# A change to a kernel

A Trainium2 kernel in raw Bass. Each change is traced through the code before it is run; then its result is given, and at the end why.

## The inputs

From the reference program:

~~~python
kernel_name = 'mk_xattn_ffn_d1_seqx_r4_6cc75c'
~~~

The reference program's inputs, by name, type and shape:

~~~text
x: float32 [4, 512, 512]
ctx_2048: float32 [4, 1601, 512]
L0_xattn_q_w: float32 [512, 512]
L0_xattn_q_b: float32 [512]
L0_xattn_k_w: float32 [512, 512]
L0_xattn_k_b: float32 [512]
L0_xattn_v_w: float32 [512, 512]
L0_xattn_v_b: float32 [512]
L0_xattn_k_img_w: float32 [512, 512]
L0_xattn_k_img_b: float32 [512]
L0_xattn_v_img_w: float32 [512, 512]
L0_xattn_v_img_b: float32 [512]
L0_xattn_o_w: float32 [512, 512]
L0_xattn_o_b: float32 [512]
L0_xattn_norm_q_w: float32 [512]
L0_xattn_norm_k_w: float32 [512]
L0_xattn_norm_k_img_w: float32 [512]
L0_ffn_router_w: float32 [32, 512]
L0_ffn_e_bias: float32 [32]
L0_ffn_W_gate: float32 [32, 512, 256]
L0_ffn_W_up: float32 [32, 512, 256]
L0_ffn_W_down: float32 [32, 256, 512]
L0_ffn_shared_gate: float32 [512, 512]
L0_ffn_shared_up: float32 [512, 512]
L0_ffn_shared_down: float32 [512, 512]
~~~

## The kernel

This version passes the check below. Parts that the changes do not touch are left out, as marked.

~~~python
from contextlib import ExitStack
import numpy as np
import concourse.bass as bass
from concourse import mybir
ALU = mybir.AluOpType
ACT = mybir.ActivationFunctionType
F32 = mybir.dt.float32
F16 = mybir.dt.float16
U32 = mybir.dt.uint32
P = 128
BASE = 16512
B, L, D = 4, 512, 512
T = B * L
NC = D // P
HEADS, HD = 16, 32
NG = HEADS // 4
TXT, IMG = 1344, 257
KT = 13
# ... lines 19 to 22 left out
QT = L // P
WS = 256.0
# ... lines 25 to 35 left out
STEPS = NG * KT
# ... lines 37 to 42 stand in the diff
TURN_SLOT = [10, 12, 14, 15]
E, TOPK, CAP, I = 32, 4, 80, 256
GRP, TOPG = 8, 3
NT = T // P
I2 = 512
NI = I2 // P
TROW = D + E
DUMMY = P
BIG = 1000.0
RING = 8
GATHERS = 4
RSCALE = 2.5
WQ, WK, WV, WKI, WVI, WO = range(6)
OB, KB, KW, QB, QW = 0, 1, 3, 5, 6
SG, SU, SD = range(3)
class Memory:
    def __init__(self, nc):
# ... lines 60 to 69 left out
        self.sel = at("sel", 172 * KB_, [P, NG, 2, P], F32)
        self.mxrow = at("mxrow", 176 * KB_, [P, NG, L], F16)
        self.vec = at("vec", 180 * KB_, [P, 7, D], F32)
        self.raw = at("raw", 194 * KB_, [P, 2, D], F32)
        self.hl0 = at("hl0", 198 * KB_, [P, 2, D], F16)
        self.rcp = at("rcp", 200 * KB_, [P, L], F32)
        self.ident = at("ident", 202 * KB_, [P, P], F16)
        self.ones = at("ones", 202 * KB_ + 256, [P, 3, NG, HD], F32)
# ... lines 78 to 80 left out
        self.chk = at("chk", 205 * KB_ + 512, [P, 2, B], F32)
# ... lines 82 to 89 left out
        self.x2t = [at(f"x2t{i}", o * KB_, [P, QT, 2, NC, P], F16) for i, o in enumerate((48, 56, 64, 76))]
        self.x1_last = at("x1_last", 8 * KB_, [P, QT, D], F32)
# ... lines 92 to 97 left out
        self.gt = [at(f"gt{i}", 44 * KB_ + 512 * i, [P, NT, GRP], F32) for i in range(6)]
        self.ex = at("ex", 16 * KB_, [P, D], F32)
        self.rc = at("rc", 18 * KB_, [P, D], F32)
        self.m16 = at("m16", 20 * KB_, [P, NT, E], F16)
        self.c16 = at("c16", 21 * KB_, [P, NT, E], F16)
        self.pv16 = at("pv16", 22 * KB_, [P, NT, E], F16)
        self.rwt = at("rwt", 23 * KB_, [P, 2, NC * E], F16)
        self.rraw = at("rraw", 23 * KB_ + 512, [P, NC * E], F32)
        self.gidx = at("gidx", 47 * KB_, [P, NT, 8], U32)
        self.top8 = at("top8", 47 * KB_ + 512, [P, NT, 8], F32)
        self.identf = at("identf", 206 * KB_, [P, P], F32)
        self.before = at("before", 206 * KB_ + 512, [P, P], F16)
        self.ones16 = at("ones16", 206 * KB_ + 768, [P, P], F16)
        self.io32 = at("io32", 198 * KB_, [P, E], F32)
        self.ebias = at("ebias", 198 * KB_ + 128, [P, E], F32)
        self.ia = at("ia", 198 * KB_ + 256, [CAP, E], F32)
        self.ib = at("ib", 198 * KB_ + 384, [CAP, E], F32)
        self.idx = at("idx", 198 * KB_ + 512, [CAP, E], U32)
        self.wsum = at("wsum", 198 * KB_ + 640, [P, NT], F32)
        self.tok = at("tok", 198 * KB_ + 704, [P, NT], F16)
        self.io8 = at("io8", 198 * KB_ + 736, [P, GRP], F32)
# ... lines 119 to 122 left out
        self.xgt = [at(f"xgt{i}", 124 * KB_ + 512 + 1280 * i, [P, NC, CAP], F32) for i in range(2)]
        self.ht = [at(f"ht{i}", 127 * KB_ + 640 * i, [P, 2, CAP], F32) for i in range(2)]
# ... lines 125 to 131 stand in the diff
        wts, keys, vals, quer, attn, nums, work = (
            m.wts, m.keys, m.vals, m.quer, m.attn, m.nums, m.work)
        sel, mxrow, vec, raw, hl0, rcp, ident = (
            m.sel, m.mxrow, m.vec, m.raw, m.hl0, m.rcp, m.ident)
# ... lines 136 to 142 stand in the diff
        def halves(at):
# ... lines 144 to 152 left out
        junk = work[:, 18 * D:19 * D]
# ... lines 154 to 176 left out
        NUM, DEN, TURN, XTURN = 6, 7, 4, 5
# ... lines 178 to 184 left out
        s_st = [event("s_st0"), event("s_st1")]
        s_i0, s_z0, s_const, s_zero = event("s_i0"), event("s_z0"), event("s_const"), event("s_zero")
# ... lines 187 to 196 left out
        a_sc, a_exp, a_av, a_img = event("a_sc"), event("a_exp"), event("a_av"), event("a_img")
        a_sum, a_den, a_ni, a_nt = event("a_sum"), event("a_den"), event("a_ni"), event("a_nt")
        a_rcp, a_sel = event("a_rcp"), event("a_sel")
# ... lines 200 to 203 left out
                                             event("n_out"))
# ... lines 205 to 210 stand in the diff
        block = ctx.enter_context(nc.Block())
        def upto(eng, sem, n):
            if n > 0:
                eng.wait_ge(sem, n)
# ... lines 215 to 220 left out
        def gn(bb, g):
            return bb * NG + g + 1
        def step(bb, s):
            return bb * STEPS + s + 1
# ... lines 225 to 231 stand in the diff
            return bb * ((KT + 1) // 2 if k % 2 == 0 else KT // 2) + k // 2 + 1
        def passes(p):
            return [(p * B + b, b) for b in range(B)]
# ... lines 235 to 237 left out
        def _(sp):
# ... lines 239 to 251 left out
            def residual(q, b, j):
                if j >= 2:
                    sp.wait_ge(n_norm, xn(q, j - 2))
                upto(sp, s_st[j % 2], 16 * ((q * QT + j) // 2))
                sp.dma_start(xres[j % 2], d["x"][b * L + j * P:b * L + (j + 1) * P, :]).then_inc(s_xres[j % 2], 16)
            def store(q, b, j):
                sp.wait_ge(o_out, xn(q, j))
                sp.dma_start(x1_dram[b * L + j * P:b * L + (j + 1) * P, :], xres[j % 2]).then_inc(s_st[j % 2], 16)
            def store_norm(q, b, j):
                sp.wait_ge(n_norm, xn(q, j))
                sp.dma_start(table[b * L + j * P:b * L + (j + 1) * P, 0:D], xn2[j % 2]).then_inc(s_tab[j % 2], 16)
# ... lines 263 to 268 stand in the diff
                load_weight(WVI)
# ... lines 270 to 319 left out
                bb, b = passes(p)[-1]
                sp.wait_ge(k_mm, slot(bb, SLOTS - 1))
# ... lines 322 to 335 stand in the diff
            pool.memset(ident[:, :], 0.0).then_inc(s_i0, 1)
            pool.wait_ge(s_i0, 1)
            pool.affine_select(out=ident[:, :], in_=ident[:, :], pattern=[[-1, P]], compare_op=ALU.not_equal, fill=1.0,
                               base=0, channel_multiplier=1).then_inc(s_const, 1)
            pool.memset(mhalf, -0.5).then_inc(s_const, 1)
# ... lines 341 to 367 left out
            def one_pass(p):
                for bb, b in passes(p):
                    for i in range(SLOTS):
# ... lines 371 to 373 left out
                        if b > 0 and i in O_SLOT:
# ... lines 375 to 380 stand in the diff
                one_pass(1)
            pool.end_ifs()
        @block.scalar
        def _(act):
# ... lines 385 to 416 left out
            def norm_high(q, j):
                act.wait_ge(n_norm, xn(q, j))
                upto(act, n_turn, xn(q, j) - 2)
                act.copy(xs2[j % 2][:, 0, :], xn2[j % 2]).then_inc(n_hi, 1)
            def norm_store(q, j):
                act.wait_ge(n_turn, xn(q, j))
                upto(act, s_x2[j % 2], 16 * ((q * QT + j) // 2))
                act.copy(x2st[j % 2], ps[:, 7 - j % 2, :].bitcast(F16)).then_inc(n_out, 1)
            def project(p, bb, b):
# ... lines 426 to 433 stand in the diff
                    if i >= 1:
# ... lines 435 to 480 left out
            def one_pass(p):
                for bb, b in passes(p):
# ... lines 483 to 487 left out
                    if p == 1:
# ... lines 489 to 494 stand in the diff
            act.end_ifs()
        @block.vector
        def _(dve):
# ... lines 498 to 570 left out
            def out_low(q, g):
                dve.wait_ge(a_hi, gn(q, g))
                dve.tensor_tensor(attn[:, g, 1, :], nums[:, g, 0, :], attn[:, g, 0, :], ALU.subtract).then_inc(a_lo, 1)
            def out_rows(q, j):
                dve.wait_ge(o_mm, xn(q, j))
                dve.wait_ge(o_bias, xn(q, j))
                dve.scalar_tensor_tensor(xres[j % 2], ps[:, 6 + j % 2, :], 1.0 / WS, xres[j % 2], ALU.mult,
                                         ALU.add).then_inc(o_out, 1)
# ... lines 579 to 582 left out
            def out_norm(q, j):
                dve.wait_ge(n_rs, xn(q, j))
                upto(dve, s_tab[j % 2], 16 * ((q * QT + j) // 2))
                dve.tensor_scalar(xn2[j % 2], xres[j % 2], mvn[j % 2][:, 0:1], rsn[j % 2], ALU.subtract,
                                  ALU.mult).then_inc(n_norm, 1)
            def norm_low(q, j):
                dve.wait_ge(n_hi, xn(q, j))
                dve.tensor_tensor(xs2[j % 2][:, 1, :], xn2[j % 2], xs2[j % 2][:, 0, :], ALU.subtract).then_inc(n_lo, 1)
# ... lines 591 to 648 left out
            def sums_and_results(p, bb, b):
                fl = lambda t: t.rearrange("p h q -> p (h q)")
                for g in range(NG):
# ... lines 652 to 657 left out
                    for n in range(4, KT):
                        s = s0 + n
                        dve.wait_ge(a_exp, unit(bb, 2 * s + 1))
                        cur = fl(prob[:, s % PROBS, :, :])
# ... lines 662 to 667 stand in the diff
                            dve.tensor_tensor(acc, fl(prob[:, (s - 1) % PROBS, :, :]), cur, ALU.add).then_inc(a_sum, 1)
                        else:
                            dve.wait_ge(a_sum, added(bb, g, n - 5))
                            dve.tensor_tensor(acc, acc, cur, ALU.add).then_inc(a_sum, 1)
# ... lines 672 to 678 left out
                dve.wait_ge(a_den, (bb + 1) * NG)
# ... lines 680 to 686 stand in the diff
                for g in range(NG):
                    for h in range(4):
                        for t in range(QT):
                            k = (g * 4 + h) * QT + t
                            bank = 4 * (k % 2)
# ... lines 692 to 743 left out
        def _(pe):
# ... lines 745 to 893 left out
            def attention(bb, b, p):
# ... lines 895 to 949 left out
                def weighted(s):
# ... lines 951 to 966 left out
                    elif n == 3:
                        pe.wait_ge(a_ni, gn(bb, g))
                        numerators(s, P, True, False).then_inc(a_av, 1)
# ... lines 970 to 975 stand in the diff
                            at = (n - 6) * P
                            mm = text_part(g - 1, at, at + P)
                            if n == 9:
                                mm.then_inc(a_den, 1)
                scores(0)
                scores(1)
                for s in range(STEPS):
                    if s + 2 < STEPS:
                        scores(s + 2)
                    weighted(s)
# ... lines 986 to 993 stand in the diff
# ... lines 994 to 996 left out
            pe.wait_ge(s_const, 4)
# ... lines 998 to 1006 left out
def lay_attention(inputs):
# ... lines 1008 to 1018 left out
    return {
        "x": np.asarray(inputs["x"]).reshape(T, D), "ctx": c, "w6": w6, "mark": mark,
        "kb": a["k_b"], "kw": a["norm_k_w"], "vb": a["v_b"].reshape(NG, P).T, "kib": a["k_img_b"],
# ... lines 1022 to 1028 stand in the diff
        wts, vec, nums, attn, sel, rcp, ident, small = m.wts, m.vec, m.nums, m.attn, m.sel, m.rcp, m.ident, m.small
        swt, x2t, hs, oneh, ioS, rt, gt = m.swt, m.x2t, m.hs, m.oneh, m.ioS, m.rt, m.gt
        ex, rc, m16, c16, pv16, rwt, rraw, gidx, top8 = (
            m.ex, m.rc, m.m16, m.c16, m.pv16, m.rwt, m.rraw, m.gidx, m.top8)
        identf, before, ones16, io32, ebias, ia, ib, idx = (
            m.identf, m.before, m.ones16, m.io32, m.ebias, m.ia, m.ib, m.idx)
# ... lines 1035 to 1041 stand in the diff
        spare = nums[:, :, :, :].rearrange("p g s q -> p (g s) q")
        xn = [spare[:, j, :] for j in range(QT)]
# ... lines 1044 to 1052 stand in the diff
        s_sc = event("s_sc")
# ... lines 1054 to 1060 stand in the diff
        e_m16, e_pos, e_oh, e_ar, e_wv, e_idx = (event(n) for n in (
            "e_m16", "e_pos", "e_oh", "e_ar", "e_wv", "e_idx"))
        e_a2 = event("e_a2")
        f_gu, f_e, f_t, f_h, f_hi, f_lo = (event(n) for n in ("f_gu", "f_e", "f_t", "f_h", "f_hi", "f_lo"))
        f_dn, f_ac = event("f_dn"), event("f_ac")
        m_xt, m_xc, m_gu, m_e, m_h, m_ht, m_hc, m_y, m_yf = (event(n) for n in (
            "m_xt", "m_xc", "m_gu", "m_e", "m_h", "m_ht", "m_hc", "m_y", "m_yf"))
        block = ctx.enter_context(nc.Block())
        def upto(eng, sem, n):
# ... lines 1070 to 1076 stand in the diff
            return (32 * k, 6) if k < 4 else (0, 7)
# ... lines 1078 to 1097 stand in the diff
                sp.dma_start(table[(LB + j) * P:(LB + j + 1) * P, 0:D], xn[j]).then_inc(s_tab, 16)
            def load_rows(k):
                upto(sp, s_o, 16 * QT * k)
                sp.dma_start(x1b[:, :, :], x1_dram[k * L:(k + 1) * L, :].rearrange("(j p) n -> p j n", p=P)).then_inc(
                    s_xl, 16)
            def results(k):
                for q in range(QT):
                    j = k * QT + q
                    sp.wait_ge(f_ac, j + 1)
                    sp.dma_start(out[j * P:(j + 1) * P, :], (x1b if k < B - 1 else x1t)[:, q, :]).then_inc(s_o, 16)
# ... lines 1108 to 1119 stand in the diff
            sp.wait_ge(e_ar, 1)
            sp.dma_start(ia[:, :], arow_sb.rearrange("a (s e) -> a s e", e=E)).then_inc(s_ia, 16)
# ... lines 1122 to 1128 left out
        def _(pool):
# ... lines 1130 to 1133 left out
            pool.memset(c16[:, 0, :], 0.0).then_inc(c, 1)
# ... lines 1135 to 1137 left out
            pool.affine_select(out=before[:, :], in_=before[:, :], pattern=[[1, P]], compare_op=ALU.is_gt, fill=0.0,
# ... lines 1139 to 1147 stand in the diff
                pool.tensor_scalar(var, mv[j][:, 1:2], 1.0, 1e-5, ALU.mult, ALU.add).then_inc(s_i0, 1)
# ... lines 1149 to 1151 left out
            pool.iota(ioS[:, :, :], [[1, CAP], [0, E]], base=0, channel_multiplier=0, allow_small_or_imprecise_dtypes=True).then_inc(c, 1)
# ... lines 1153 to 1174 left out
        def _(act):
# ... lines 1176 to 1178 left out
            def gate_tanh(n):
                act.wait_ge(f_gu, n + 1)
                upto(act, f_t, n)
                act.activation(ex[:, :], ps[:, n % 2, :], ACT.Tanh, scale=0.5 / WS).then_inc(f_e, 1)
            def gate_high(n):
                act.wait_ge(f_h, n + 1)
                if n % NI == 0:
                    upto(act, f_dn, n)
                act.copy(hs[:, 0, n % NI, :], rc[:, :]).then_inc(f_hi, 1)
            def norm_high(j):
                act.wait_ge(n_norm, j + 1)
                act.copy(xs[j][:, 0, :], xn[j]).then_inc(n_hi, 1)
            def norm_store(j):
                act.wait_ge(n_turn, j + 1)
                act.copy(x2t[B - 1][:, j, :, :, :].rearrange("p a c k -> p (a c k)"),
                         ps[:, TURN_BANK[j], :].bitcast(F16)).then_inc(n_out, 1)
# ... lines 1195 to 1221 stand in the diff
                act.wait_ge(m_gu, n + 1)
                upto(act, m_h, n)
                act.activation(eg[:, :], ps[0:CAP, 7 if n % 2 == 0 else 0, 0:I], ACT.Tanh, scale=0.5).then_inc(m_e, 1)
# ... lines 1225 to 1240 left out
        def _(dve):
            count = [0]
            def chain(ins):
                count[0] += 1
                ins.then_inc(link, 1)
                dve.wait_ge(link, count[0])
# ... lines 1247 to 1253 stand in the diff
                dve.wait_ge(link, count[0])
                dve.wait_ge(t_mt, g + 1)
                dve.scalar_tensor_tensor(nums[:, g, 0, :], nums[:, g, 1, :], vbias[:, g:g + 1], nums[:, g, 0, :],
                                         ALU.add, ALU.add).then_inc(t_at, 1)
            def out_low(g):
                dve.wait_ge(t_hi, g + 1)
# ... lines 1260 to 1266 stand in the diff
                chain(dve.bn_stats(st6, x1t[:, j, :]))
                dve.bn_aggr(mv[j], st6).then_inc(n_mv, 1)
            def out_norm(j):
                dve.wait_ge(n_rs, j + 1)
                dve.tensor_scalar(xn[j], x1t[:, j, :], mv[j][:, 0:1], rs[j], ALU.subtract, ALU.mult).then_inc(n_norm, 1)
            def norm_low(j):
                dve.wait_ge(n_hi, j + 1)
                TT(xs[j][:, 1, :], xn[j], xs[j][:, 0, :], ALU.subtract).then_inc(n_lo, 1)
            def gate(n):
                dve.wait_ge(f_e, n + 1)
                upto(dve, f_lo, n)
                dve.scalar_tensor_tensor(rc[:, :], ex[:, :], 1.0, ps[:, n % 2, :], ALU.add, ALU.mult).then_inc(f_t, 1)
                dve.wait_ge(f_t, n + 1)
                dve.scalar_tensor_tensor(rc[:, :], rc[:, :], 0.5 / WS / WS, ps[:, 2 + n % 2, :], ALU.mult,
                                         ALU.mult).then_inc(f_h, 1)
# ... lines 1282 to 1342 stand in the diff
                chain(ins)
            def top_index(values):
                for j in range(NT):
                    ins = dve.max_index(gidx[:, j, :], top8[:, j, :], values[:, j, :])
                chain(ins)
# ... lines 1348 to 1439 stand in the diff
                dve.tensor_copy(xgt[n % 2][:, :, :].rearrange("p c s -> p (c s)"), ps[:, 6, 0:NC * CAP]).then_inc(m_xc, 1)
            def hidden(n):
                gu = ps[0:CAP, 7 if n % 2 == 0 else 0, :]
                dve.wait_ge(m_e, n + 1)
# ... lines 1444 to 1451 stand in the diff
                    rows_copy(n + 2)
# ... lines 1453 to 1455 left out
        def _(pe):
# ... lines 1457 to 1485 left out
            def route(j):
                if j >= LB:
                    pe.wait_ge(n_out, j - LB + 1)
                return product(ps[:, ROUTER, j * E:(j + 1) * E], lambda a, c: x2t[j // QT][:, j % QT, a, c, :],
                               lambda z, c: rwt[:, z, c * E:(c + 1) * E], NC)
            def gate_up(n):
                bk, it = n // NI, n % NI
                upto(pe, f_h, n - 1)
                for w, bank in ((SG, n % 2), (SU, 2 + n % 2)):
                    mm = product(ps[:, bank, :], lambda a, c: swt[w][:, a, c * D + it * P:c * D + (it + 1) * P],
                                 lambda z, c: x2t[bk][:, :, z, c, :], NC)
                mm.then_inc(f_gu, 1)
# ... lines 1498 to 1504 left out
            def down_first(bk):
# ... lines 1506 to 1508 left out
                for q in range(2):
                    upto(pe, f_ac, bk * 4 + q - 1)
                    down_part(bk, q, range(NI - 1))
# ... lines 1512 to 1521 stand in the diff
                for k in range(CAP * E // 512):
                    row, bank = slot_row(k)
# ... lines 1524 to 1585 stand in the diff
# ... lines 1586 to 1610 left out
# ... lines 1611 to 1616 stand in the diff
# ... lines 1617 to 1630 left out
def build(nc, d, out):
    x1_dram = nc.dram_tensor("x1", (T, D), F32).ap()
# ... lines 1633 to 1640 stand in the diff
# ... lines 1641 to 1649 left out
~~~

## The check

Each version is built for the chip and then run in the instruction-level simulator with its race detector on. The run must end, and the outputs must be finite and agree with the reference within bounds. A version can fail by a data race, a semaphore race, a deadlock, NaN or inf, wrong values, a read of memory that it has not written, or a refusal by the build. The simulator fills memory that was never written with NaN and refuses most reads of bytes that still belong to an earlier tile. The race detector takes semaphore waits and drains, with what follows from them, as order. Queue order serves between TensorE's matmuls and transposes, except in the row-tile case below; on another engine it does not order a compute instruction's write after an earlier compute instruction's read, whatever the distance. It also counts as data races, when nothing orders them, two engines on one PSUM bank and 32-partition quadrant, reads included; two matmuls from different row tiles of one tiling mode into one bank and quadrant; and two Pool instructions in which different Q7 cores both read or both write the same 16 partitions, the cores being counted from each operand's start partition. A wait on an engine's compute instruction covers its earlier compute instructions. Most reads of SBUF or PSUM bytes last written under another tensor's name are refused, padding included.

## Change 1, to the kernel above

~~~diff
--- before.py
+++ after.py
@@ -37,6 +37,8 @@
 UNITS = 2 * STEPS
 PROBS = 4
 ADDS = 9
+PRODUCT_SUMS = 2
+SEL_BANK = [(0, 2), (1, 3), (4, 5), (6, 7)]
 HALF = L // 2
 NORM_SLOT = [8, 9, 12, 13]
 LOW_SLOT = [9, 10, 13, 14]
@@ -125,7 +127,7 @@
         self.eg = at("eg", 128 * KB_ + 512, [CAP, I], F32)
         self.hh = at("hh", 129 * KB_ + 512, [CAP, I], F32)
         self.yf = [at(f"yf{i}", (108 + 2 * i) * KB_, [CAP, D], F32) for i in range(2)]
-def attention_program(nc, m, d, x1_dram, x2_dram, table, out):
+def attention_program(nc, m, d, x1_dram, x2_dram, table, out, s_turned, s_xr):
     with ExitStack() as ctx:
         def event(name):
             return ctx.enter_context(nc.semaphore(name))
@@ -136,7 +138,7 @@
         ones, mark, mx, small, chk, vb2, flag = (
             m.ones, m.mark, m.mx, m.small, m.chk, m.vb2, m.flag)
         swt, sstage = m.swt, m.sstage
-        ps = ctx.enter_context(nc.psum_tensor("ps", [P, 8, 512], F32))
+        ps = m.ps
         prob = work[:, 0:16 * D].rearrange("p (s h q) -> p s h q", s=PROBS, h=4)
         sums = [work[:, 16 * D:20 * D].rearrange("p (h q) -> p h q", h=4),
                 attn[:, :, :, :].rearrange("p g s q -> p (g s q)").bitcast(F32).rearrange("p (h q) -> p h q", h=4)]
@@ -205,6 +207,7 @@
         s_tab, s_x2 = [event("s_tab0"), event("s_tab1")], [event("s_x20"), event("s_x21")]
         s_fw = [event(f"s_fw{i}") for i in range(3)]
         f_wlo = event("f_wlo")
+        l_bias = event("l_bias")
         f_chk, f_sum, f_flag = event("f_chk"), event("f_sum"), event("f_flag")
         m_sc, m_max, m_neg, m_turn, m_row = (event("m_sc"), event("m_max"), event("m_neg"), event("m_turn"),
                                              event("m_row"))
@@ -225,7 +228,7 @@
         def unit(bb, u):
             return bb * UNITS + u + 1
         def added(bb, g, a):
-            return (bb * NG + g) * ADDS + a + 1
+            return (bb * NG + g) * ADDS + a + 1 - PRODUCT_SUMS * (bb // B)
         def rows_of(n):
             return LAST if n == 1 else P
         def loads(bb, k):
@@ -263,6 +266,18 @@
             def store_turned(q, b, j):
                 sp.wait_ge(n_out, xn(q, j))
                 sp.dma_start(x2_dram[b * L + j * P:b * L + (j + 1) * P, :], x2st[j % 2]).then_inc(s_x2[j % 2], 16)
+            def last_loads(p, bb):
+                sp.wait_ge(f_wlo, 3 * p + 2)
+                sp.dma_start(m.x1_last[:, :, :], d["x"][(B - 1) * L:B * L, :].rearrange(
+                    "(j p) n -> p j n", p=P)).then_inc(s_xr, 16)
+                for j in range(2):
+                    for sem in (s_st, s_tab, s_x2):
+                        sp.wait_ge(sem[j], 16 * (p + 1) * (B - 1) * QT // 2)
+                sp.wait_ge(a_sc, step(bb, STEPS - 1))
+                for k in range(B - 1):
+                    sp.dma_start(m.x2t[k][:, :, :, :, :].rearrange("p j a c k -> p j (a c k)"),
+                                 x2_dram[k * L:(k + 1) * L, :].rearrange("(j p) n -> p j n", p=P)).then_inc(
+                        s_turned[min(k, 1)], 16)
             def one_pass(p):
                 load_weight(WKI)
                 load_ctx(p * B, 0, 0)
@@ -322,14 +337,17 @@
                 sp.wait_ge(v_mm, kvn(bb, KT - 1))
                 for i in range(3):
                     sp.dma_start(sstage[i][:, :], d["w3"][i]).then_inc(s_fw[i], 16)
-                for j in range(2):
-                    for sem in (s_st, s_tab, s_x2):
-                        sp.wait_ge(sem[j], 16 * (p + 1) * (B - 1) * QT // 2)
+                last_loads(p, bb)
             one_pass(0)
             sp.wait_ge(s_zero, 32)
             sp.wait_ge(f_flag, 1)
             with sp.If(sp.value_load(flag[0:1, 0:1], min_val=0, max_val=1) > 0):
+                sp.wait_ge(s_turned[0], 16)
+                sp.wait_ge(s_turned[1], 32)
+                sp.wait_ge(l_bias, QT)
                 one_pass(1)
+                sp.wait_ge(s_turned[0], 32)
+                sp.wait_ge(s_turned[1], 64)
             sp.end_ifs()
         @block.gpsimd
         def _(pool):
@@ -375,6 +393,11 @@
                             add_bias(out_batch(bb - 1), O_SLOT.index(i))
                         if b > 0 and i - 1 in O_SLOT:
                             out_scale(out_batch(bb - 1), O_SLOT.index(i - 1))
+                bb, b = passes(p)[-1]
+                pool.wait_ge(s_xr, 16 * (p + 1))
+                pool.wait_ge(a_den, gn(bb, NG - 1))
+                for j in range(QT):
+                    pool.tensor_tensor(m.x1_last[:, j, :], m.x1_last[:, j, :], vec[:, OB, :], ALU.add).then_inc(l_bias, 1)
             one_pass(0)
             pool.wait_ge(f_flag, 1)
             with pool.If(pool.value_load(flag[0:1, 0:1], min_val=0, max_val=1) > 0):
@@ -426,8 +449,11 @@
                 q = out_batch(bb - 1) if b else None
                 if bb > 0:
                     act.wait_ge(a_av, step(bb - 1, STEPS - 2))
-                    act.wait_ge(a_sum, added(bb - 1, NG - 1, ADDS - 2))
-                    act.wait_ge(a_den, gn(bb - 1, NG - 2))
+                    if b > 0:
+                        act.wait_ge(a_sum, added(bb - 1, NG - 1, ADDS - 2))
+                        act.wait_ge(a_den, gn(bb - 1, NG - 2))
+                    else:
+                        act.wait_ge(a_den, gn(bb - 1, NG - 1))
                 for i in range(SLOTS):
                     if i >= 2 and i - 2 in KV_AT:
                         value_out(bb, KV_AT[i - 2])
@@ -489,6 +515,8 @@
                         act.wait_ge(m_row, bb - B + 1)
                     exponentials(bb, b)
             one_pass(0)
+            act.wait_ge(a_rcp, B)
+            act.activation(junk, rcp[:, :], ACT.Copy, accum_out=chk[:, 0, B - 1:B]).then_inc(f_chk, 1)
             act.wait_ge(f_flag, 1)
             with act.If(act.value_load(flag[0:1, 0:1], min_val=0, max_val=1) > 0):
                 one_pass(1)
@@ -662,6 +690,8 @@
                         if n == KT - 1:
                             dve.wait_ge(a_av, step(bb, s))
                             dve.tensor_copy(nums[:, g, 0, :], ps[:, NUM, :]).then_inc(a_nt, 1)
+                        if b == B - 1 and g == NG - 1 and n >= KT - PRODUCT_SUMS:
+                            continue
                         if n == 4:
                             if g >= 2:
                                 dve.wait_ge(a_den, gn(bb, g - 2))
@@ -680,7 +710,8 @@
                 dve.reciprocal(rcp[:, :], ps[:, DEN, :]).then_inc(a_rcp, 1)
             def check_sums(b):
                 dve.wait_ge(a_rcp, b + 1)
-                dve.tensor_reduce(chk[:, 0, b:b + 1], rcp[:, :], mybir.AxisListType.X, ALU.add).then_inc(f_chk, 1)
+                if b < B - 1:
+                    dve.tensor_reduce(chk[:, 0, b:b + 1], rcp[:, :], mybir.AxisListType.X, ALU.add).then_inc(f_chk, 1)
                 dve.tensor_reduce(chk[:, 1, b:b + 1], rcp[:, :], mybir.AxisListType.X, ALU.min).then_inc(f_chk, 1)
             def maxima(bb):
                 n0 = (bb - B) * HEADS * QT
@@ -970,6 +1001,10 @@
                         mixed_text(s - 1, 0, L).then_inc(a_av, 1)
                     else:
                         numerators(s, P, False, n == KT - 1).then_inc(a_av, 1)
+                        if b == B - 1 and g == NG - 1 and n >= KT - PRODUCT_SUMS:
+                            for h in range(4):
+                                pe.matmul(ps[h * HD:(h + 1) * HD, DEN, :], ones[:, 0, g, :],
+                                          prob[:, s % PROBS, h, :], start=False, stop=False)
                         if g > 0 and 6 <= n < 10:
                             if n == 6:
                                 pe.wait_ge(a_sum, added(bb, g - 1, ADDS - 1))
@@ -986,8 +1021,14 @@
                 if b + 1 < B:
                     key(bb + 1, 0)
                     value(bb + 1, 0)
-                pe.wait_ge(a_sum, added(bb, NG - 1, ADDS - 1))
+                    pe.wait_ge(a_sum, added(bb, NG - 1, ADDS - 1))
+                else:
+                    pe.wait_ge(a_sum, added(bb, NG - 1, ADDS - 1 - PRODUCT_SUMS))
                 text_part(NG - 1, 0, L, last=True).then_inc(a_den, 1)
+                if b == B - 1:
+                    pe.wait_ge(a_rcp, bb + 1)
+                    for t, bank in ((1, SEL_BANK[0][0]), (0, SEL_BANK[0][1])):
+                        pe.matmul(ps[:, bank, :], sel[:, 0, t, :], rcp[:, :], start=True, stop=True)
             def one_pass(p):
                 for bb, b in passes(p):
                     project(bb, b)
@@ -1022,7 +1063,7 @@
         "kiw": a["norm_k_img_w"], "vib": a["v_img_b"].reshape(NG, P).T, "qb": a["q_b"], "qw": a["norm_q_w"],
         "ob": a["o_b"],
     }
-def ffn_program(nc, m, d, x1_dram, x2_dram, table, out):
+def ffn_program(nc, m, d, x1_dram, table, out, s_turned):
     with ExitStack() as ctx:
         def event(name):
             return ctx.enter_context(nc.semaphore("f_" + name))
@@ -1035,7 +1076,7 @@
         wsum, tok, io8, sio, wring, xg, xgt, ht, eg, hh, yf = (
             m.wsum, m.tok, m.io8, m.sio, m.wring, m.xg, m.xgt, m.ht, m.eg, m.hh, m.yf)
         arow_sb = m.arow[:, :]
-        ps = ctx.enter_context(nc.psum_tensor("f_ps", [P, 8, 512], F32))
+        ps = m.ps
         mhalf, vbias = small[:, 16:17], small[:, 20:24]
         st6, mv, var, rs = small[:, 25:31], [small[:, 32 + 2 * j:34 + 2 * j] for j in range(QT)], small[:, 44:45], \
             [small[:, 40 + j:41 + j] for j in range(QT)]
@@ -1044,9 +1085,9 @@
         xs = [spare[:, QT + j, :].bitcast(F16).rearrange("p (s n) -> p s n", s=2) for j in range(QT)]
         x1t, x1b = m.x1_last, m.x1_block
         LB = (B - 1) * QT
-        s_r, s_xr = event("s_r"), event("s_xr")
+        s_r = event("s_r")
         s_xl = event("s_xl")
-        s_x2, s_tab = [event("s_x20"), event("s_x21")], event("s_tab")
+        s_tab = event("s_tab")
         s_o, s_ia, s_wt = event("s_o"), event("s_ia"), event("s_wt")
         s_ring = [event(f"s_ring{i}") for i in range(RING)]
         s_g = [event(f"s_g{i}") for i in range(GATHERS)]
@@ -1054,7 +1095,7 @@
         s_const, s_i0 = event("s_const"), event("s_i0")
         r_lo = event("r_lo")
         t_sel, t_mt, t_at, t_hi, t_lo = (event(n) for n in ("t_sel", "t_mt", "t_at", "t_hi", "t_lo"))
-        t_bias, t_mm, t_out = event("t_bias"), event("t_mm"), event("t_out")
+        t_mm, t_out = event("t_mm"), event("t_out")
         n_mv, n_rs = event("n_mv"), event("n_rs")
         n_norm, n_hi, n_lo, n_turn, n_out = (event(n) for n in ("n_norm", "n_hi", "n_lo", "n_turn", "n_out"))
         e_r, e_ez, link = event("e_r"), event("e_ez"), event("link")
@@ -1070,7 +1111,6 @@
             if n > 0:
                 eng.wait_ge(sem, n)
         ROUTER, POSITION = 6, 7
-        SEL_BANK = [(0, 2), (1, 3), (4, 5), (6, 7)]
         OUT_BANK = [4, 5, 7, 4]
         TURN_BANK = [5, 7, 4, 5]
         def slot_row(k):
@@ -1078,20 +1118,13 @@
         N_CONST = 10
         @block.sync
         def _(sp):
-            def load_turned(b):
-                sp.dma_start(x2t[b][:, :, :, :, :].rearrange("p j a c k -> p j (a c k)"),
-                             x2_dram[b * L:(b + 1) * L, :].rearrange("(j p) n -> p j n", p=P)).then_inc(s_x2[min(b, 1)], 16)
             def load_expert(n):
                 sp.dma_start(wring[n % RING][:, :], d["wx"][n]).then_inc(s_ring[n % RING], 16)
-            sp.dma_start(x1t[:, :, :], d["x"][(B - 1) * L:B * L, :].rearrange("(j p) n -> p j n", p=P)).then_inc(s_xr, 16)
-            load_turned(0)
             sp.dma_start(rraw[:, :], d["rw"]).then_inc(s_r, 16)
             sp.dma_start(ebias[:, :], d["ebias"].partition_broadcast(P)).then_inc(s_r, 16)
-            load_turned(1)
-            load_turned(2)
             for n in (0, 1, 2, 4, 5):
                 load_expert(n)
-            sp.wait_ge(t_sel, NG)
+            sp.wait_ge(t_sel, NG - 1)
             load_expert(3)
             for j in range(QT):
                 sp.wait_ge(n_norm, j + 1)
@@ -1108,12 +1141,12 @@
             load_rows(0)
             results(0)
             load_rows(1)
+            sp.wait_ge(f_gu, 2 * NI)
+            load_expert(7)
+            results(1)
+            load_rows(2)
             sp.wait_ge(e_wv, 1)
             sp.dma_start(table[0:T, D:TROW].rearrange("(j p) n -> p j n", p=P), rt[5][:, :, :]).then_inc(s_wt, 16)
-            results(1)
-            load_rows(2)
-            sp.wait_ge(f_gu, 2 * NI)
-            load_expert(7)
             sp.wait_ge(f_gu, 3 * NI)
             load_expert(6)
             results(2)
@@ -1139,9 +1172,6 @@
                                base=0, channel_multiplier=-1).then_inc(c, 1)
             pool.iota(io8[:, :], [[1, GRP]], base=0, channel_multiplier=0, allow_small_or_imprecise_dtypes=True).then_inc(c, 1)
             pool.iota(io32[:, :], [[1, E]], base=0, channel_multiplier=0, allow_small_or_imprecise_dtypes=True).then_inc(c, 1)
-            pool.wait_ge(s_xr, 16)
-            for j in range(QT):
-                pool.tensor_tensor(x1t[:, j, :], x1t[:, j, :], vec[:, OB, :], ALU.add).then_inc(t_bias, 1)
             for j in range(QT):
                 pool.wait_ge(n_mv, j + 1)
                 upto(pool, n_rs, j)
@@ -1195,27 +1225,29 @@
             for g in range(NG):
                 out_high(g)
             gate_tanh(0)
-            norm_high(0)
             gate_high(0)
-            norm_high(1)
-            norm_store(0)
-            norm_high(2)
-            norm_store(1)
-            norm_high(3)
-            norm_store(2)
-            norm_store(3)
+            gate_tanh(1)
+            gate_high(1)
+            for j in range(QT):
+                norm_high(j)
+            for j in range(QT):
+                norm_store(j)
+            gate_tanh(2)
+            gate_high(2)
             act.wait_ge(e_r, 1)
             act.activation(rt[0][:, :, :].rearrange("p j e -> p (j e)"), ps[:, ROUTER, :], ACT.Exp,
                            scale=-1.0 / WS).then_inc(e_ez, 1)
-            for n in range(1, 15):
+            for n in range(3, 13):
                 gate_tanh(n)
                 gate_high(n)
+            gate_tanh(13)
             act.wait_ge(e_a2, NT)
             for k in range(CAP * E // 512):
                 row, bank = slot_row(k)
                 cp = act.copy(arow_sb[:, k * 512:(k + 1) * 512], ps[row:row + 1, bank, :])
             cp.then_inc(e_ar, 1)
-            for n in range(15, 4 * NI):
+            gate_high(13)
+            for n in range(14, 4 * NI):
                 gate_tanh(n)
                 gate_high(n)
             def expert_tanh(n):
@@ -1247,7 +1279,7 @@
             TT = dve.tensor_tensor
             def weigh(g):
                 image, text = SEL_BANK[g]
-                dve.wait_ge(t_sel, g + 1)
+                upto(dve, t_sel, g)
                 count[0] += 1
                 TT(nums[:, g, 1, :], nums[:, g, 1, :], ps[:, image, :], ALU.mult).then_inc(link, 1)
                 TT(nums[:, g, 0, :], nums[:, g, 0, :], ps[:, text, :], ALU.mult).then_inc(t_mt, 1)
@@ -1260,7 +1292,6 @@
                 TT(attn[:, g, 1, :], nums[:, g, 0, :], attn[:, g, 0, :], ALU.subtract).then_inc(t_lo, 1)
             def out_rows(j):
                 dve.wait_ge(t_mm, j + 1)
-                dve.wait_ge(t_bias, j + 1)
                 dve.scalar_tensor_tensor(x1t[:, j, :], ps[:, OUT_BANK[j], :], 1.0 / WS, x1t[:, j, :], ALU.mult,
                                          ALU.add).then_inc(t_out, 1)
                 dve.wait_ge(t_out, j + 1)
@@ -1282,61 +1313,17 @@
             def gate_low(n):
                 dve.wait_ge(f_hi, n + 1)
                 TT(hs[:, 1, n % NI, :], rc[:, :], hs[:, 0, n % NI, :], ALU.subtract).then_inc(f_lo, 1)
-            def residual(bk):
-                if bk < B - 1:
+            def residual(bk, *tiles):
+                if bk < B - 1 and tiles[0] == 0:
                     dve.wait_ge(s_xl, 16 * (bk + 1))
-                for q in range(4):
+                for q in tiles:
                     dve.wait_ge(f_dn, bk * 4 + q + 1)
                     xq = (x1b if bk < B - 1 else x1t)[:, q, :]
                     dve.scalar_tensor_tensor(xq, ps[:, 4 + q % 2, :], 1.0 / WS, xq, ALU.mult, ALU.add).then_inc(f_ac, 1)
-            dve.memset(ia[:, :], 0.0).then_inc(s_const, 1)
-            weigh(0)
-            weigh(1)
-            out_low(0)
-            weigh(2)
-            out_low(1)
-            weigh(3)
-            dve.wait_ge(s_r, 32)
-            chain(dve.tensor_scalar(rwt[:, 0, :], rraw[:, :], WS, None, ALU.mult))
-            dve.scalar_tensor_tensor(rwt[:, 1, :], rraw[:, :], WS, rwt[:, 0, :], ALU.mult, ALU.subtract).then_inc(r_lo, 1)
-            out_low(2)
-            out_low(3)
-            out_rows(0)
-            out_norm(0)
-            gate(0)
-            norm_low(0)
-            gate_low(0)
-            out_rows(1)
-            out_norm(1)
-            norm_low(1)
-            out_rows(2)
-            out_norm(2)
-            norm_low(2)
-            out_rows(3)
-            out_norm(3)
-            norm_low(3)
             fl = lambda t: t[:, :, :].rearrange("p j e -> p (j e)")
             scores, sc, masked, mask, tmp, wv = rt
-            dve.wait_ge(s_const, N_CONST)
-            dve.wait_ge(e_ez, 1)
-            chain(dve.tensor_scalar(fl(tmp), fl(scores), 1.0, None, ALU.add))
-            chain(dve.reciprocal(fl(scores), fl(tmp)))
-            chain(TT(sc[:, :, :], scores[:, :, :], ebias[:, :].unsqueeze(1).to_broadcast([P, NT, E]), ALU.add))
             q4 = sc[:, :, :].rearrange("p j (g k) -> p (j g) k", k=4)
             G = [fl(t) for t in gt]
-            chain(TT(G[0], q4[:, :, 0], q4[:, :, 1], ALU.max))
-            gate(1)
-            chain(TT(G[1], q4[:, :, 0], q4[:, :, 1], ALU.min))
-            gate_low(1)
-            chain(TT(G[2], q4[:, :, 2], q4[:, :, 3], ALU.max))
-            chain(TT(G[3], q4[:, :, 2], q4[:, :, 3], ALU.min))
-            chain(TT(G[4], G[0], G[2], ALU.max))
-            gate(2)
-            chain(TT(G[5], G[0], G[2], ALU.min))
-            gate_low(2)
-            chain(TT(G[0], G[1], G[3], ALU.max))
-            chain(TT(G[1], G[5], G[0], ALU.max))
-            chain(TT(G[2], G[4], G[1], ALU.add))
             def top(values):
                 for j in range(NT):
                     ins = dve.max(top8[:, j, :], values[:, j, :])
@@ -1348,92 +1335,147 @@
             def is_rank(dst, r, iota, n):
                 chain(TT(dst[:, :, :], gt[5][:, :, r:r + 1].to_broadcast([P, NT, n]),
                          iota[:, :].unsqueeze(1).to_broadcast([P, NT, n]), ALU.is_equal))
-            gate(3)
-            top(gt[2])
-            gate_low(3)
-            top_index(gt[2])
-            chain(dve.tensor_copy(gt[5][:, :, :], gidx[:, :, :]))
-            is_rank(gt[0], 0, io8, GRP)
-            is_rank(gt[1], 1, io8, GRP)
-            chain(TT(gt[0][:, :, :], gt[0][:, :, :], gt[1][:, :, :], ALU.add))
-            is_rank(gt[1], 2, io8, GRP)
-            chain(TT(gt[0][:, :, :], gt[0][:, :, :], gt[1][:, :, :], ALU.add))
-            gate(4)
-            residual(0)
-            gate_low(4)
-            chain(TT(masked[:, :, :].rearrange("p j (g k) -> p (j g) k", k=4), q4,
-                     G[0].unsqueeze(2).to_broadcast([P, NT * GRP, 4]), ALU.mult))
-            chain(dve.tensor_scalar(fl(masked), fl(masked), 0.0, None, ALU.add))
-            gate(5)
-            top(masked)
-            gate_low(5)
-            top_index(masked)
-            gate(6)
-            chain(dve.tensor_copy(gt[5][:, :, :], gidx[:, :, :]))
-            is_rank(mask, 0, io32, E)
-            gate_low(6)
-            is_rank(tmp, 1, io32, E)
-            chain(TT(mask[:, :, :], mask[:, :, :], tmp[:, :, :], ALU.add))
-            is_rank(tmp, 2, io32, E)
-            gate(7)
-            chain(TT(mask[:, :, :], mask[:, :, :], tmp[:, :, :], ALU.add))
-            is_rank(tmp, 3, io32, E)
-            gate_low(7)
-            chain(TT(mask[:, :, :], mask[:, :, :], tmp[:, :, :], ALU.add))
-            chain(dve.tensor_copy(fl(m16), fl(mask)))
-            for j in range(1, NT):
-                chain(TT(c16[:, j, :], c16[:, j - 1, :], m16[:, j - 1, :], ALU.add))
-                if j == 5:
-                    gate(8)
-            dve.sem_inc(e_m16, 1)
-            chain(TT(fl(tmp), fl(scores), fl(mask), ALU.mult))
-            chain(dve.tensor_reduce(wsum[:, :], tmp[:, :, :], mybir.AxisListType.X, ALU.add))
-            chain(dve.tensor_scalar(wsum[:, :], wsum[:, :], 1e-20, None, ALU.add))
-            chain(dve.reciprocal(wsum[:, :], wsum[:, :]))
-            chain(dve.scalar_tensor_tensor(wv[:, :, :], tmp[:, :, :], RSCALE, wsum[:, :].unsqueeze(2).to_broadcast([P, NT, E]),
-                                           ALU.mult, ALU.mult))
-            residual(1)
-            gate_low(8)
-            dve.wait_ge(e_pos, 1)
-            chain(dve.scalar_tensor_tensor(fl(tmp), ps[:, POSITION, :], float(CAP), fl(mask), ALU.is_lt, ALU.mult))
-            chain(dve.scalar_tensor_tensor(fl(masked), ps[:, POSITION, :], -BIG, fl(tmp), ALU.add, ALU.mult))
-            chain(dve.tensor_scalar(fl(pv16), fl(masked), BIG, None, ALU.add))
+            def also(dst, src):
+                chain(TT(dst[:, :, :], dst[:, :, :], src[:, :, :], ALU.add))
+            def counted(a, z):
+                for j in range(a, z):
+                    chain(TT(c16[:, j, :], c16[:, j - 1, :], m16[:, j - 1, :], ALU.add))
             def one_hot(j):
                 if j >= 2:
                     dve.wait_ge(e_a2, j - 1)
                 TT(oneh[:, j % 2, :, :], ioS[:, :, :], pv16[:, j, :].unsqueeze(1).to_broadcast([P, CAP, E]),
                    ALU.is_equal).then_inc(e_oh, 1)
+            dve.memset(ia[:, :], 0.0).then_inc(s_const, 1)
+            weigh(0)
+            weigh(1)
+            out_low(0)
+            weigh(2)
+            out_low(1)
+            weigh(3)
+            out_low(2)
+            dve.wait_ge(s_r, 32)
+            chain(dve.tensor_scalar(rwt[:, 0, :], rraw[:, :], WS, None, ALU.mult))
+            dve.scalar_tensor_tensor(rwt[:, 1, :], rraw[:, :], WS, rwt[:, 0, :], ALU.mult, ALU.subtract).then_inc(r_lo, 1)
+            out_low(3)
+            gate(0)
+            gate_low(0)
+            gate(1)
+            out_rows(0)
+            gate_low(1)
+            out_norm(0)
+            out_rows(1)
+            norm_low(0)
+            out_norm(1)
+            out_rows(2)
+            norm_low(1)
+            out_norm(2)
+            out_rows(3)
+            norm_low(2)
+            out_norm(3)
+            norm_low(3)
+            gate(2)
+            dve.wait_ge(s_const, N_CONST)
+            dve.wait_ge(e_ez, 1)
+            chain(dve.tensor_scalar(fl(tmp), fl(scores), 1.0, None, ALU.add))
+            gate_low(2)
+            chain(dve.reciprocal(fl(scores), fl(tmp)))
+            chain(TT(sc[:, :, :], scores[:, :, :], ebias[:, :].unsqueeze(1).to_broadcast([P, NT, E]), ALU.add))
+            gate(3)
+            chain(TT(G[0], q4[:, :, 0], q4[:, :, 1], ALU.max))
+            chain(TT(G[1], q4[:, :, 0], q4[:, :, 1], ALU.min))
+            gate_low(3)
+            chain(TT(G[2], q4[:, :, 2], q4[:, :, 3], ALU.max))
+            chain(TT(G[3], q4[:, :, 2], q4[:, :, 3], ALU.min))
+            chain(TT(G[4], G[0], G[2], ALU.max))
+            chain(TT(G[5], G[0], G[2], ALU.min))
+            gate(4)
+            chain(TT(G[0], G[1], G[3], ALU.max))
+            chain(TT(G[1], G[5], G[0], ALU.max))
+            chain(TT(G[2], G[4], G[1], ALU.add))
+            top(gt[2])
+            residual(0, 0, 1)
+            top_index(gt[2])
+            chain(dve.tensor_copy(gt[5][:, :, :], gidx[:, :, :]))
+            is_rank(gt[0], 0, io8, GRP)
+            residual(0, 2)
+            is_rank(gt[1], 1, io8, GRP)
+            also(gt[0], gt[1])
+            is_rank(gt[1], 2, io8, GRP)
+            also(gt[0], gt[1])
+            chain(TT(masked[:, :, :].rearrange("p j (g k) -> p (j g) k", k=4), q4,
+                     G[0].unsqueeze(2).to_broadcast([P, NT * GRP, 4]), ALU.mult))
+            residual(0, 3)
+            chain(dve.tensor_scalar(fl(masked), fl(masked), 0.0, None, ALU.add))
+            gate_low(4)
+            top(masked)
+            gate(5)
+            top_index(masked)
+            gate_low(5)
+            chain(dve.tensor_copy(gt[5][:, :, :], gidx[:, :, :]))
+            is_rank(mask, 0, io32, E)
+            is_rank(tmp, 1, io32, E)
+            also(mask, tmp)
+            gate(6)
+            is_rank(tmp, 2, io32, E)
+            gate_low(6)
+            also(mask, tmp)
+            is_rank(tmp, 3, io32, E)
+            also(mask, tmp)
+            chain(dve.tensor_copy(fl(m16), fl(mask)))
+            gate(7)
+            counted(1, 6)
+            gate_low(7)
+            counted(6, NT)
+            dve.sem_inc(e_m16, 1)
+            gate(8)
+            chain(TT(fl(tmp), fl(scores), fl(mask), ALU.mult))
+            chain(dve.tensor_reduce(wsum[:, :], tmp[:, :, :], mybir.AxisListType.X, ALU.add))
+            chain(dve.tensor_scalar(wsum[:, :], wsum[:, :], 1e-20, None, ALU.add))
+            chain(dve.reciprocal(wsum[:, :], wsum[:, :]))
+            residual(1, 0, 1)
+            chain(dve.scalar_tensor_tensor(wv[:, :, :], tmp[:, :, :], RSCALE, wsum[:, :].unsqueeze(2).to_broadcast([P, NT, E]),
+                                           ALU.mult, ALU.mult))
+            dve.wait_ge(e_pos, 1)
+            chain(dve.scalar_tensor_tensor(fl(tmp), ps[:, POSITION, :], float(CAP), fl(mask), ALU.is_lt, ALU.mult))
+            residual(1, 2)
+            chain(dve.scalar_tensor_tensor(fl(masked), ps[:, POSITION, :], -BIG, fl(tmp), ALU.add, ALU.mult))
+            chain(dve.tensor_scalar(fl(pv16), fl(masked), BIG, None, ALU.add))
+            residual(1, 3)
             dve.wait_ge(s_tab, 16 * QT)
             one_hot(0)
             one_hot(1)
+            gate_low(8)
+            one_hot(2)
+            one_hot(3)
             chain(TT(fl(wv), fl(wv), fl(tmp), ALU.mult))
             dve.sem_inc(e_wv, 1)
-            for n in range(9, 13):
+            for n in range(9, 12):
                 gate(n)
-                if n < 12:
-                    gate_low(n)
-                one_hot(2 * (n - 8))
-                one_hot(2 * (n - 8) + 1)
-            residual(2)
-            gate_low(12)
+                one_hot(2 * n - 14)
+                gate_low(n)
+                one_hot(2 * n - 13)
+            gate(12)
             one_hot(10)
             one_hot(11)
+            residual(2, 0, 1)
+            one_hot(12)
+            residual(2, 2)
+            one_hot(13)
+            residual(2, 3)
+            gate_low(12)
+            one_hot(14)
+            one_hot(15)
             gate(13)
             gate_low(13)
-            for j in (12, 13):
-                one_hot(j)
-            gate(14)
-            gate_low(14)
-            for j in (14, 15):
-                one_hot(j)
-            gate(15)
-            gate_low(15)
             dve.wait_ge(s_ia, 16)
             chain(dve.tensor_scalar(ib[:, :], ia[:, :], 0.0, None, ALU.is_equal))
             chain(dve.tensor_scalar(ib[:, :], ib[:, :], sio[0:CAP, 0:1], None, ALU.mult))
             chain(dve.scalar_tensor_tensor(ib[:, :], ia[:, :], float(T), ib[:, :], ALU.add, ALU.add))
             dve.tensor_copy(idx[:, :], ib[:, :]).then_inc(e_idx, 1)
-            residual(3)
+            gate(14)
+            gate_low(14)
+            gate(15)
+            gate_low(15)
             def rows_copy(n):
                 dve.wait_ge(m_xt, n + 1)
                 upto(dve, m_gu, n - 1)
@@ -1444,8 +1486,9 @@
                 upto(dve, m_ht, n)
                 chain(dve.scalar_tensor_tensor(hh[:, :], eg[:, :], 1.0, gu[:, 0:I], ALU.add, ALU.mult))
                 dve.scalar_tensor_tensor(hh[:, :], hh[:, :], 0.5, gu[:, I:2 * I], ALU.mult, ALU.mult).then_inc(m_h, 1)
-            for n in range(2):
-                rows_copy(n)
+            rows_copy(0)
+            rows_copy(1)
+            residual(3, 0, 1, 2, 3)
             hidden(0)
             for n in range(E):
                 if n + 2 < E:
@@ -1512,10 +1555,9 @@
                 pe.wait_ge(f_lo, bk * NI + NI)
                 for q in range(2):
                     down_part(bk, q, (NI - 1,)).then_inc(f_dn, 1)
-            def down_last(bk):
-                for q in range(2, 4):
-                    pe.wait_ge(f_ac, bk * 4 + q - 1)
-                    down_part(bk, q, range(NI)).then_inc(f_dn, 1)
+            def down_next(bk, q):
+                pe.wait_ge(f_ac, bk * 4 + q - 1)
+                down_part(bk, q, range(NI)).then_inc(f_dn, 1)
             def slots_of(j):
                 pe.wait_ge(e_oh, j + 1)
                 flat = oneh[:, j % 2, :, :].rearrange("p s e -> p (s e)")
@@ -1524,62 +1566,61 @@
                     mm = pe.matmul(ps[row:row + 1, bank, :], tok[:, j:j + 1], flat[:, k * 512:(k + 1) * 512],
                                    start=(j == 0), stop=(j == NT - 1))
                 mm.then_inc(e_a2, 1)
-            for g in range(NG):
+            for g in range(1, NG):
                 spread(g)
             pe.wait_ge(t_mt, 1)
-            pe.wait_ge(s_x2[0], 16)
+            pe.wait_ge(s_turned[0], 16)
             gate_up(0)
+            pe.wait_ge(t_mt, 2)
+            gate_up(1)
             for j in range(QT):
                 output(j)
             pe.wait_ge(r_lo, 1)
-            pe.wait_ge(t_mt, NG)
             for j in range(QT):
                 route(j)
-            pe.wait_ge(s_x2[1], 32)
-            for j in range(QT, 2 * QT):
+            pe.wait_ge(s_turned[1], 32)
+            for j in range(QT, 3 * QT):
                 route(j)
-            turn_out(0)
-            turn_out(1)
-            for j in range(2 * QT, 3 * QT):
-                route(j)
-            turn_out(2)
-            turn_out(3)
+            for j in range(QT):
+                turn_out(j)
+            gate_up(2)
             for j in range(3 * QT, NT):
                 rt_last = route(j)
             rt_last.then_inc(e_r, 1)
-            for n in range(1, 5):
-                gate_up(n)
+            gate_up(3)
+            gate_up(4)
             down_first(0)
-            down_last(0)
+            down_next(0, 2)
+            down_next(0, 3)
             for n in range(5, 9):
                 gate_up(n)
             down_first(1)
-            down_last(1)
             pe.wait_ge(s_const, N_CONST)
             pe.wait_ge(e_m16, 1)
             flat = lambda t: t[:, :, :].rearrange("p j e -> p (j e)")
             pe.wait_ge(e_ez, 1)
             pe.matmul(ps[:, POSITION, :], before[:, :], flat(m16), start=True, stop=False)
             pe.matmul(ps[:, POSITION, :], ones16[:, :], flat(c16), start=False, stop=True).then_inc(e_pos, 1)
+            down_next(1, 2)
+            down_next(1, 3)
+            slots_of(0)
+            slots_of(1)
             for n in range(9, 13):
                 gate_up(n)
-                slots_of(2 * (n - 9))
-                slots_of(2 * (n - 9) + 1)
+                slots_of(2 * n - 16)
+                slots_of(2 * n - 15)
             down_first(2)
-            slots_of(8)
-            slots_of(9)
-            down_last(2)
             slots_of(10)
             slots_of(11)
-            gate_up(13)
+            down_next(2, 2)
+            down_next(2, 3)
             slots_of(12)
             slots_of(13)
-            gate_up(14)
+            gate_up(13)
             slots_of(14)
             slots_of(15)
+            gate_up(14)
             gate_up(15)
-            down_first(3)
-            down_last(3)
             def turn_rows(n):
                 pe.wait_ge(s_g[n % GATHERS], 16 * (n // GATHERS + 1))
                 upto(pe, m_xc, n)
@@ -1611,6 +1652,9 @@
             pe.wait_ge(e_ar, 1)
             turn_rows(0)
             turn_rows(1)
+            down_first(3)
+            down_next(3, 2)
+            down_next(3, 3)
             gate_up_rows(0)
             for n in range(E):
                 if n + 1 < E:
@@ -1633,8 +1677,12 @@
     x2_dram = nc.dram_tensor("x2t_rows", (T, 2 * D), F16).ap()
     table = nc.dram_tensor("table", (T + DUMMY, TROW), F32).ap()
     m = Memory(nc)
-    attention_program(nc, m, d, x1_dram, x2_dram, table, out)
-    ffn_program(nc, m, d, x1_dram, x2_dram, table, out)
+    with ExitStack() as ctx:
+        m.ps = ctx.enter_context(nc.psum_tensor("ps", [P, 8, 512], F32))
+        s_turned = [ctx.enter_context(nc.semaphore(n)) for n in ("s_turned0", "s_turned1")]
+        s_xr = ctx.enter_context(nc.semaphore("s_xr"))
+        attention_program(nc, m, d, x1_dram, x2_dram, table, out, s_turned, s_xr)
+        ffn_program(nc, m, d, x1_dram, table, out, s_turned)
 def kernel(**inputs):
     import concourse.bacc as bacc
     from concourse.bass_utils import run_bass_kernel_spmd
~~~

### Trace

1. Hunks in order.
 - Constants: `PRODUCT_SUMS = 2`, `SEL_BANK` global.
 - PSUM: one tensor `m.ps` serves both programs. `s_turned` and `s_xr` are outer semaphores.
 - `added` loses 2 per finished pass; new `l_bias`.
 - SP attention: `last_loads` fills `x1_last` and `x2t[0..2]`; waits inside the If.
 - Pool: bias add on `x1_last`. ACT: project wait changed; one `chk` column summed by ACT through `junk`.
 - DVE: two adds skipped in the last group. PE: direct DEN matmuls, early `sel` matmuls into banks 0 and 2.
 - FFN: matching loads, `t_bias` and `spread(0)` removed; SP, ACT, DVE and PE orders rewritten; `residual` split, `down_last` becomes `down_next`.

2. Sum counts. A group adds at n=4..12, which is 9. For b=3, g=3 the `continue` drops n=11 and 12, so pass 0 ends at 16*9-2=142. PE waits for `added(3,3,6)` = 15*9+6+1 = 142, which is met. For bb=4 the first sum is 16*9+1-2=143, the next increment. For bb=7, `bb // B` is still 1, as it must be. `nums` is copied before the `continue`, so `a_nt` stays. Counts agree.

3. DEN products. `sums[1]` is `attn` bitcast to F32 and `sums[0]` is a plain slice of `work`, so `work` and `prob` are F32, like `ones`. Each output sits on one 32-partition quadrant, 512 columns, one bank. `start=False` adds where the bits are set. `text_part(2)` wrote these columns at n=6..9 of the same group without ending the accumulation; the actual start is in left-out lines. Index 0 of `ones` as the text selector is also set by unseen lines.
 Can ACT overwrite `prob` while these matmuls read it? They follow the `a_av` increment, so `a_av` does not cover them. For b=0 of pass 1, however, ACT waits for `a_den, gn(bb - 1, NG - 1)`, a later PE instruction. Closed.

4. Early select. PE waits for `a_rcp, bb + 1`, then writes banks 0 and 2 from `sel` and `rcp`. DVE needs `a_den` for the reciprocal, and PE issues that before its wait, so there is no cycle. Every last score was exponentiated before PE's last numerators, hence the score banks have been read. Does something overwrite banks 0 and 2 before `weigh(0)`? If pass 1 runs, it redoes the select. If not, only the flag check (`f_sum`) remains, and its lines are left out. `weigh(0)` uses `upto(dve, t_sel, 0)`, no wait, so it rests on the end of the first block.

5. The check sum. `f_chk` gets 2 increments for each of b=0..2 and one from DVE at b=3, plus one from ACT: 8 as before. ACT waits for `a_rcp` at B=4 before reading `rcp`; `junk` lies in `sums[0]`, last read by PE before `a_den` for group 2, which precedes `a_rcp`. ACT increments before its flag wait, so there is no cycle. A full-count wait would need all eight; the consumer is unseen. An ACTIVATE with an accumulator output is a form the Trainium skill gives.

6. `last_loads`. `x1_last` occupies 8 to 16 KiB. `f_wlo >= 3p+2` implies two staged weights have been split; the staging addresses are left out. The x2 rows read from DRAM are covered: each parity waits for 16*3*4/2 = 96 per pass. `x2t[0..2]` covers 48 to 72 KiB; the gate is `a_sc` of the last step, which ends the reads of keys and queries. That those bytes are the keys is not printed.
 `s_turned[1]` carries two DMAs, but all waits are for full totals (32, 64), so the warning in the Trainium skill on DMA about a shared semaphore is met. In pass 1, SP first waits for 16, 32 and `l_bias` 4. At the end it waits for 32 and 64, so FFN waits of 16 and 32 cannot pass early.

7. Pool waits for `s_xr` 16*(p+1) before the bias add, SBUF operands only. `out_rows` loses its `t_bias` wait; the add lies in the earlier block, whose end orders it.

8. FFN start. PE spreads g=1..3 into banks 1,3,4,5,6,7; `t_sel` totals 3, and `weigh(g)` waits for g, SP for 3. `gate_up(0)` writes 0 and 2 after `t_mt` 1; `gate_up(1)` writes 1 and 3 after `t_mt` 2. The removed `t_mt, NG` guarded bank 6 for `route`. `output` consumes the low halves, and DVE runs `weigh(3)` before `out_low(3)`; its exact wait is unseen. Turn banks 5, 7, 4: DVE now runs `out_rows(1)` before `norm_low(0)`, `out_rows(2)` before `norm_low(1)`, `out_rows(3)` before `norm_low(2)`, so the banks have been read.

9. Deadlock, first blocks. DVE `gate(0)`, `gate_low(0)`, `gate(1)` match ACT tanh/high 0 then tanh 1. `out_rows(0)` needs no later ACT work. ACT issues four `norm_high`, then stores; PE's `turn_out` needs `norm_low`, which precedes DVE `gate(2)`. `gate_up(2)` precedes the routes that wait for `n_out`. DVE `gate(2)` precedes its `e_ez` wait, and ACT's `gate_high(2)` needs only that. ACT `gate_high(4)` needs `f_dn` 4; DVE runs all of `residual(0)` before `gate_low(4)`. Closed.

10. Middle. PE needs `e_m16` after `down_first(1)`; DVE signals it after `gate_low(7)`, before `residual(1,0,1)`. Position then precedes `down_next(1,2)`, whose `f_ac` 5 is DVE's next residual. DVE's position reads precede `one_hot(0)`, so `slots_of(0)` may write bank 7. `gate_low(8)` needs `f_dn` 8, and `residual(1,3)` precedes it. At n=9: `one_hot(4)` needs `e_a2` 3; PE runs slots 2 and 3 after `gate_up(9)`. At n=11: one-hots 8 and 9 need `e_a2` 7 and 8, from slots 6 and 7 after `gate_up(11)`.

11. End. `one_hot(12)` needs slot 10, issued after `down_first(2)`; `one_hot(13)` needs slot 11, before `down_next(2,2)`. `gate_low(13)` needs ACT's copy after `e_a2` 16; PE runs slots 14 and 15 from one-hots already issued. SP reaches `e_ar` directly after `results(2)`, so the `s_ia` wait is met. `gate_up(14)` waits for `f_h` 13, already made.
 SP's moved table store: `load_rows(2)` needs `f_ac` 8, before `e_wv` on DVE; no cycle.

12. Block 3 now follows `rows_copy(0)` and `rows_copy(1)`. PE runs turns 0 and 1, then the downs; DVE copies, then residuals. Order matches. `xgt` at 124.5 to 127 KiB is now written before `down_first(3)` reads `hs` and the down weights. Does it overlap them? Their addresses are not printed, so this stays open without evidence of a fault.

13. Weighing. Counts, banks and cross-engine order close wherever the lines are printed. The riskiest new access is the load of `x2t[0..2]` beside running attention, closed by `sp.wait_ge(a_sc, step(bb, STEPS - 1))`. What remains are unseen addresses (`hs` against `xgt`) and the bank of the flag sum. The forecast is a pass.

Verdict before the run: it passes the check (chance of passing: 75 in 100).

### Result

The version passed the check. It also gave the right result on a Trainium2 chip.

## Why change 1 passed

A near version failed with a data race:

~~~text
PsumBankConflict: PSUM bank conflict (core 0): DVE READ(ps) and the earlier PE WRITE(ps) both use PSUM bank 0, partitions 0-31, and nothing orders them: the earlier instruction is PE instruction #6351 and engine DVE is only synchronized with PE instructions through #6339.
Prior Instruction I-29448 :  PE Matmult out=[dt.float32@ps_set:[[4096, 128], [1, 512]]] in=[dt.float16@x2t0_76_set+128:[[4096, 128], [1024, 4], [1, 128]], dt.float16@sg_70_set+2560:[[4096, 128], [1, 128]]] start_tensor_calc=False stop_tensor_calc=False tile_size=(128, 128) tile_position=(0, 0) 
[cut]
~~~

From that version to this one:

~~~diff
--- before.py
+++ after.py
@@ -1569,4 +1569,5 @@
             for g in range(1, NG):
                 spread(g)
+            pe.wait_ge(t_mt, 1)
             pe.wait_ge(s_turned[0], 16)
             gate_up(0)
~~~

The place that breaks most easily is banks 0 and 2 at the head of the second program. The change moves the select for g=0 into the attention program, writing `ps[:, bank, :]` for `SEL_BANK[0]` = (0, 2), and starts PE with `for g in range(1, NG)`. DVE's `weigh(0)` still reads banks 0 and 2 in its two multiplies. `gate_up(0)` writes banks `n % 2` = 0 and `2 + n % 2` = 2.

What keeps them apart is `pe.wait_ge(t_mt, 1)`: `t_mt` is incremented by the second multiply of `weigh(0)`, and a wait on a DVE instruction covers the earlier one.

The near version lacked exactly that line. Its message names a DVE read of bank 0 and an earlier PE write, a matmul with `x2t0` and `sg` operands, which are those of `gate_up(0)`; the DVE line is cut, but the added wait covers DVE work only up to `weigh(0)`'s second multiply and removes the fault, so the DVE read is `weigh(0)`'s. `upto(dve, t_sel, g)` waits for nothing at g=0, and it could only put DVE after PE, not `gate_up(0)` after DVE's read; the message says that nothing else orders the pair.

The rule is the check's: two engines on one PSUM bank and quadrant must be ordered. The PSUM page of the Trainium skill says the chip raises `PSUM_COLLISION` when two engines access them at the same time. The near version on a chip: not run.

The trace in hindsight. Step 8 decided it: `gate_up(0)` "writes 0 and 2 after `t_mt` 1", the wait the near version lacks. Yet step 13 names the load of `x2t[0..2]` as the riskiest new access, not this pair.

Recounted: `added` 142 and 143, `f_chk` 8, and 96 per parity all hold.
The pass settles, for the simulator, the doubts left open over `hs` against `xgt`, the bank of the flag sum and the staging addresses. Steps 3, 4, 5, 6, 8 and 12 rested in part on left-out lines. The chip's right result is a separate run.

To carry over. When a select or other PSUM write moves into an earlier program, check that the first later matmul into the same banks still waits for the reader's last read, as `gate_up(0)` waits for `t_mt`.
